# A change to a kernel

A Trainium2 kernel in raw Bass. Each change is traced through the code before it is run; then its result is given, and at the end why.

## The inputs

From the reference program:

~~~python
kernel_name = 'mk_macaron_d1_jaxref_r2_87d737'
~~~

The reference program's inputs, by name, type and shape:

~~~text
L0_attn_x: float32 [2, 4096, 512]
L0_attn_Wq: float32 [512, 512]
L0_attn_Wk: float32 [512, 512]
L0_attn_Wv: float32 [512, 512]
L0_attn_Wo: float32 [512, 512]
L0_attn_bo: float32 [512]
L0_ffn_attn_mask: bool [2048, 2048]
L0_ffn_Wg: float32 [512, 16]
L0_ffn_Wq: float32 [16, 512, 64]
L0_ffn_bq: float32 [16, 64]
L0_ffn_Wkv: float32 [16, 512, 128]
L0_ffn_bkv: float32 [16, 128]
L0_ffn_Wo: float32 [16, 64, 512]
L0_ffn_bo: float32 [512]
L0_ffn_ln_g: float32 [512]
L0_ffn_ln_b: float32 [512]
~~~

## The kernel

This version passes the check below. Parts that the changes do not touch are left out, as marked.

~~~python
from contextlib import ExitStack
import concourse.bass as bass
from concourse import mybir
P = 128
BATCH, LEN, E = 2, 4096, 512
H, D = 16, 32
QUADS = P // D
GROUPS = E // P
C = 128
CHUNKS = LEN // C
DA = D + 1
TOK = BATCH * C
EPS = 1e-5
# ... lines 14 to 25 left out
HI, LO = 0, 1
# ... lines 27 to 33 left out
class Signal:
    def __init__(self, sem, per, by=1, base=0):
        self.sem, self.per, self.by, self.base = sem, per, by, base
    def upto(self, i, k=0):
        return self.sem, self.at(i, k)
    def at(self, i, k=0):
        return i * (self.per * self.by) + (self.base + self.by * (k + 1))
def build(nc, x, Wq, Wk, Wv, Wo, attn_bo, ln_g, ln_b, out):
    with ExitStack() as ctx:
# ... lines 43 to 48 left out
        def sig(name, per, by=1, base=0):
            return Signal(sem(name), per, by, base)
# ... lines 51 to 56 left out
        neg_half = sb("neg_half", [P, BATCH])
# ... lines 58 to 78 left out
        stat2 = sb("stat2", [P, BATCH, 2])
        var0 = sb("var0", [P, BATCH])
        var1 = sb("var1", [P, BATCH])
        var2 = sb("var2", [P, BATCH])
        rstd0 = sb("rstd0", [P, BATCH])
        rstd1 = sb("rstd1", [P, BATCH])
        rstd2 = sb("rstd2", [P, BATCH])
# ... lines 86 to 95 left out
        AM = sb("AM", [P, 4, E])
        A = sb("A", [P, BATCH, 2, GROUPS, E], F16)
# ... lines 98 to 109 left out
        Y = sb("Y", [P, BATCH, E])
# ... lines 111 to 140 left out
        stat2_raw, stat2_done = sig("stat2_raw", 2), sig("stat2_done", 2)
        var0_done, var1_done, var2_done = sig("var0_done", 1), sig("var1_done", 1), sig("var2_done", 1)
        neg_mean_done, offset1_done = sig("neg_mean_done", 1), sig("offset1_done", 1)
        rstd0_done, rstd1_done, rstd2_done = sig("rstd0_done", 1), sig("rstd1_done", 1), sig("rstd2_done", 1)
        x1bo_done = sig("x1bo_done", 1)
        g0_done, g2_done = sig("g0_done", 2), sig("g2_done", 2)
# ... lines 147 to 150 left out
        k_filled, k_exp, k_relu = sig("k_filled", 2), sig("k_exp", 2), sig("k_relu", 2)
        k_phi, k_hi, k_lo, k_spread = sig("k_phi", 2), sig("k_hi", 2), sig("k_lo", 2), sig("k_spread", 2)
        v_filled, v_hi, v_lo = sig("v_filled", 2), sig("v_hi", 2), sig("v_lo", 2)
        x_turned = [sig(f"x_turned{b}", 1, 16) for b in range(BATCH)]
        q_turned = [sig(f"q_turned{b}", 1, 16) for b in range(BATCH)]
        k_turned = [sig(f"k_turned{b}", 1, 16) for b in range(BATCH)]
        attn_turned = [sig(f"attn_turned{b}", 1, 16) for b in range(BATCH)]
# ... lines 158 to 163 stand in the diff
        s_added, s_hi, s_lo = sig("s_added", 2), sig("s_hi", 2), sig("s_lo", 2)
        attn_hi, attn_lo = sig("attn_hi", 2), sig("attn_lo", 2)
        out_filled, x2_done = sig("out_filled", 2), sig("x2_done", 2)
        x2_gained, y_done = sig("x2_gained", 2), sig("y_done", 2)
        y_stored = sig("y_stored", 1, 16)
        steps = CHUNKS
# ... lines 170 to 175 left out
        class Step:
# ... lines 177 to 179 left out
            def chunk(self, ahead):
                return self.t * 2 + (self.r + ahead)
# ... lines 182 to 185 left out
            def has(self, ahead):
                return not self.number or 0 <= self.chunk(ahead) < steps
            def before(self):
                if self.number and self.chunk(0) == -1:
                    return Step(0, steps + 2)
                return Step(self.t, self.r - 1)
        def run(eng, body):
            for s in range(1, 4):
                body(Step(0, s))
# ... lines 195 to 201 stand in the diff
        passed = {e: sem(f"passed_{e}") for e in ("sp", "pool", "dve", "act")}
        def stand(eng, name):
            eng.sem_inc(passed[name], 1)
        block = ctx.enter_context(nc.Block())
        @block.sync
        def _(sp):
            def load_x(i):
                sp.dma_start(X[:, i], x[:, i * C:(i + 1) * C, :].rearrange("b p e -> p b e")).then_inc(x_loaded[i], 16)
            load_x(0)
            sp.dma_start(gain[:], ln_g.rearrange("(a n) -> a n", a=1).to_broadcast([P, E])).then_inc(gain_loaded, 16)
            sp.dma_start(shift[:], ln_b.rearrange("(a n) -> a n", a=1).to_broadcast([P, E])).then_inc(shift_loaded, 16)
            for m in W_ORDER:
                sp.dma_start(wnat[m], weights[m].rearrange("(c p) e -> p c e", p=P)).then_inc(w_loaded[m], 16)
            sp.dma_start(obias[:], attn_bo.rearrange("(a n) -> a n", a=1).to_broadcast([P, E])).then_inc(obias_loaded, 16)
            load_x(1)
            def ops(st):
                s, n, f, back = st.chunk(0), st.chunk(1), st.chunk(2), st.chunk(-1)
                PROJECT, ATTEND, FRONT, FINISH = st.has(1), st.has(0), st.has(2), st.has(-1)
                class Ops:
                    def turn_x(b):
                        if not FRONT:
                            return
                        if PROJECT:
                            sp.wait_ge(*v_filled.upto(n, b))
                            stand(sp, "sp")
                        sp.wait_ge(*x_lo.upto(f, b))
# ... lines 228 to 230 left out
                    def turn_k(b):
                        if not PROJECT:
                            return
                        if FINISH:
                            sp.wait_ge(*sc_filled.upto(back, 4 * b + 3))
                            stand(sp, "sp")
                        sp.wait_ge(*k_lo.upto(n, b))
# ... lines 238 to 242 left out
                    def turn_q(b):
# ... lines 244 to 252 left out
                        sp.wait_ge(*q_spread.upto(n, b))
# ... lines 254 to 256 left out
                    def turn_attn(b):
                        if not ATTEND:
                            return
                        if FINISH:
                            sp.wait_ge(*out_filled.upto(back, b))
                            stand(sp, "sp")
                        sp.wait_ge(*attn_lo.upto(s, b))
# ... lines 264 to 277 left out
            def opening():
                early, first, second = ops(Step(0, -2)), ops(Step(0, -1)), ops(Step(0, 0))
                early.turn_x(0)
                early.turn_x(1)
                first.turn_q(0)
                first.turn_k(0)
                first.turn_x(0)
                first.turn_q(1)
                first.turn_x(1)
                first.turn_k(1)
# ... lines 288 to 294 stand in the diff
            count = [0]
            def link(ins):
                count[0] += 1
                ins.then_inc(pool_step, 1)
                pool.wait_ge(pool_step, count[0])
            g.memset(neg_half[:], -0.5)
# ... lines 301 to 311 left out
            def ops(st):
                s, n, f, back = st.chunk(0), st.chunk(1), st.chunk(2), st.chunk(-1)
                PROJECT, ATTEND, FRONT, FINISH = st.has(1), st.has(0), st.has(2), st.has(-1)
                class Ops:
                    def x1_bias():
# ... lines 317 to 321 left out
                        if FINISH:
                            pool.wait_ge(*x2_done.upto(back, 1))
                        g.tensor_tensor(X1BO[:, st.parity(1)], X1[:],
                                        obias[:].unsqueeze(1).to_broadcast([P, BATCH, E]), ALU.add).then_inc(x1bo_done.sem, 1)
                    def rstd0_of_x():
# ... lines 327 to 332 left out
                        g.tensor_scalar(var0[:], stat0[:, :, 1], 1.0 + EPS, EPS * EPS, ALU.mult, ALU.add).then_inc(var0_done.sem, 1)
                        pool.wait_ge(*var0_done.upto(f))
                        g.tensor_tensor(rstd0[:], var0[:], neg_half[:], ALU.pow).then_inc(rstd0_done.sem, 1)
                    def rstd1_of_x1():
# ... lines 337 to 343 left out
                        g.tensor_scalar(var1[:], stat1[:, :, 1], 1.0, EPS, ALU.mult, ALU.add).then_inc(var1_done.sem, 1)
                        g.tensor_tensor(neg_mean[:], stat1[:, :, 0], minus_one[:], ALU.mult).then_inc(neg_mean_done.sem, 1)
                        pool.wait_ge(*var1_done.upto(f))
                        g.tensor_tensor(rstd1[:], var1[:], neg_half[:], ALU.pow).then_inc(rstd1_done.sem, 1)
                        pool.wait_ge(*neg_mean_done.upto(f))
                        pool.wait_ge(*rstd1_done.upto(f))
                        g.tensor_tensor(offset1[:], neg_mean[:], rstd1[:], ALU.mult).then_inc(offset1_done.sem, 1)
                    def rstd2_of_x2():
                        if not FINISH:
                            return
                        if st.has(-2):
                            pool.wait_ge(*g2_done.upto(st.chunk(-2), 1))
                        pool.wait_ge(*stat2_done.upto(back, 1))
                        stand(pool, "pool")
# ... lines 358 to 365 stand in the diff
                        stand(pool, "pool")
                        am = AM[:, k % 4].rearrange("p (h q) -> p h q", h=QUADS)
                        g.affine_select(out=am, in_=am, compare_op=ALU.is_ge, fill=0.0, base=0,
                                        pattern=[[0, QUADS], [1, C]], channel_multiplier=-1).then_inc(sc_cut.sem, 1)
                    def split_a(b, hg):
# ... lines 371 to 376 stand in the diff
                        if not PROJECT:
                            return
                        pool.wait_ge(*k_hi.upto(n, b))
                        stand(pool, "pool")
                        hi = KN[st.parity(1)][:, b]
                        g.tensor_copy(hi[:, :, K_HI + 1:SLOTS], hi[:, :, K_HI].unsqueeze(2).to_broadcast([P, H, 2, D])).then_inc(k_spread.sem, 1)
                    def spread_q(b):
                        if not PROJECT:
                            return
                        pool.wait_ge(*q_hi.upto(n, b))
                        stand(pool, "pool")
                        g.tensor_copy(QN[:, b, :, Q_LAST], QN[:, b, :, Q_HI]).then_inc(q_spread.sem, 1)
                    def split_s(b):
                        if not (ATTEND and PROJECT):
                            return
                        pool.wait_ge(*s_hi.upto(s, b))
                        pool.wait_ge(*av_filled.upto(s, 2 * b + 1))
                        stand(pool, "pool")
                        g.tensor_tensor(SS[:, b], S[:, b], SC_HI[:, b], ALU.subtract).then_inc(s_lo.sem, 1)
# ... lines 396 to 420 left out
            def opening():
# ... lines 422 to 434 left out
                second.cut(0, 1)
                second.split_a(0, 1)
                second.split_a(0, 2)
                second.cut(0, 3)
                second.split_a(0, 3)
                second.spread_k(0)
                second.cut(1, 1)
# ... lines 442 to 447 stand in the diff
            def square(j, c):
                m = W_ORDER[j]
                act.wait_ge(w_loaded[m], 16)
                if j or c:
                    act.wait_ge(w_summed, j * GROUPS + c)
                a.activation(wsq, wnat[m][:, c], ACT.Square, accum_out=sumsq[:, m, c:c + 1]).then_inc(w_summed, 1)
            def w_half(j, c):
# ... lines 455 to 457 left out
                a.activation(wT[m][:, HI, c], W_BANKS[k][:], ACT.Copy, scale=w_scale[:, m:m + 1]).then_inc(wT_hi, 1)
            def ops(st):
                s, n, f, back = st.chunk(0), st.chunk(1), st.chunk(2), st.chunk(-1)
                PROJECT, ATTEND, FRONT, FINISH = st.has(1), st.has(0), st.has(2), st.has(-1)
                class Ops:
                    def next_x():
# ... lines 464 to 467 left out
                        start = st.chunk(4) * C
                        a.dma_start(X[:, st.parity(4)], x[:, bass.ds(start, C), :].rearrange("b p e -> p b e")).then_inc(x_loaded[st.parity(4)], 16)
                    def store_y():
                        if not FINISH:
                            return
# ... lines 473 to 478 stand in the diff
                        act.wait_ge(*rstd0_done.upto(f))
                        if not PROJECT:
                            act.wait_ge(gain_scaled, 1)
                        else:
                            act.wait_ge(*x_lo.upto(n, b))
                        a.activation(TP[b][:], gain[:], ACT.Identity, bias=1.0, scale=rstd0[:, b:b + 1]).then_inc(g0_done.sem, 1)
# ... lines 485 to 491 stand in the diff
                            act.wait_ge(*x_lo.upto(n, b))
                        else:
                            act.wait_ge(*attn_lo.upto(back, b))
                        a.activation(TP[b][:], gain[:], ACT.Identity, bias=1.0, scale=rstd2[:, b:b + 1]).then_inc(g2_done.sem, 1)
                    def normalise(b):
                        if not FRONT:
                            return
                        act.wait_ge(*offset1_done.upto(f))
                        if ATTEND:
                            act.wait_ge(*attn_lo.upto(s, b))
                        a.activation(TP[b][:], X1[:, b], ACT.Identity, bias=offset1[:, b:b + 1],
                                     scale=rstd1[:, b:b + 1]).then_inc(xn_done.sem, 1)
                    def x_half(b):
                        if not FRONT:
                            return
                        act.wait_ge(*xn_done.upto(f, b))
                        if PROJECT:
                            act.wait_ge(*x_turned[b].upto(n))
                        a.activation(XH[:, b, HI], TP[b][:], ACT.Copy, scale=X_UP).then_inc(x_hi.sem, 1)
                    def exp_relu_k(b):
# ... lines 512 to 520 left out
                    def exp_relu_q(b):
# ... lines 522 to 530 left out
                    def q_half(b):
                        if not PROJECT:
                            return
                        act.wait_ge(*q_phi.upto(n, b))
                        if ATTEND:
                            act.wait_ge(*q_turned[b].upto(s))
                        a.activation(QN[:, b, :, Q_HI:Q_LO], PJ[b].rearrange("p (h d) -> p h d", d=D).unsqueeze(2).to_broadcast([P, H, Q_LO - Q_HI, D]),
                                     ACT.Copy, scale=f_scale[:, 0:1]).then_inc(q_hi.sem, 1)
                    def k_half(b):
                        if not PROJECT:
                            return
                        act.wait_ge(*k_phi.upto(n, b))
                        if FINISH:
                            act.wait_ge(*st_filled.upto(back, 2 * b + 1))
# ... lines 545 to 551 stand in the diff
                        if k >= 4:
                            act.wait_ge(*a_lo.upto(s, k - 4))
                        elif FINISH:
                            act.wait_ge(*a_lo.upto(back, k + 4))
                        a.activation(AM[:, k % 4], SC[hg % 2][:], ACT.Copy, scale=SUM_DOWN).then_inc(sc_copied.sem, 1)
                    def split_a(b, hg):
# ... lines 558 to 564 stand in the diff
                    def v_half(b):
                        if not PROJECT:
                            return
                        act.wait_ge(*v_filled.upto(n, b))
                        if FINISH:
                            act.wait_ge(*av_filled.upto(back, 2 * b + 1))
                            act.wait_ge(*st_filled.upto(back, 2 * b + 1))
                        a.activation(VN[st.parity(1)][:, b, HI, :, 0:D], PJ[b].rearrange("p (h d) -> p h d", h=H),
                                     ACT.Copy, scale=V_SCALE).then_inc(v_hi.sem, 1)
                    def sums(b):
                        if not ATTEND:
                            return
                        act.wait_ge(*av_filled.upto(s, 2 * b + 1))
                        if FINISH:
                            act.wait_ge(*rden_done.upto(back, b))
                        av = AV2[:, :, 0:2 * QUADS * DA].rearrange("p f (h d) -> p f h d", d=DA)
                        a.activation(DEN[:, b], av[:, :, :, D], ACT.Identity, bias=den_eps[:, 0:1]).then_inc(den_done.sem, 1)
                    def attn_half(b):
                        if not ATTEND:
                            return
                        act.wait_ge(*attn_done.upto(s, b))
                        if FINISH:
                            act.wait_ge(*attn_turned[b].upto(back))
                        a.activation(ATTN[:, b, HI], TP[b][:], ACT.Copy, scale=ATTN_UP).then_inc(attn_hi.sem, 1)
                    def s_half(b):
                        if not (ATTEND and PROJECT):
                            return
                        act.wait_ge(*s_added.upto(s, b))
                        if FINISH:
                            act.wait_ge(*s_lo.upto(back, b))
                        a.activation(SC_HI[:, b], S[:, b], ACT.Copy, scale=low_rows[:, 0:1]).then_inc(s_hi.sem, 1)
# ... lines 596 to 636 left out
            def opening():
# ... lines 638 to 701 left out
                second.copy_scores(0, 3)
                second.exp_relu_k(1)
                second.k_half(0)
                second.next_x()
                second.split_a(0, 3)
                second.copy_scores(1, 1)
                second.split_a(1, 0)
# ... lines 709 to 714 stand in the diff
            count = [0]
            def link(ins):
                count[0] += 1
                ins.then_inc(dve_setup, 1)
# ... lines 719 to 726 left out
            def half_gain():
                dve.wait_ge(gain_loaded, 16)
                v.tensor_scalar(gain[:], gain[:], 0.5, None, ALU.mult).then_inc(gain_scaled, 1)
            def half_shift():
                dve.wait_ge(shift_loaded, 16)
                v.tensor_scalar(shift[:], shift[:], 0.5, None, ALU.mult).then_inc(shift_scaled, 1)
            def row_sums(j):
                m = W_ORDER[j]
                dve.wait_ge(w_summed, (j + 1) * GROUPS)
# ... lines 736 to 740 left out
            def scale_w(j):
                m = W_ORDER[j]
                at = slice(m, m + 1)
# ... lines 744 to 747 left out
                v.tensor_scalar(w_scale[:, at], rpow2[:, at], TOP / HALF_EXP, None, ALU.mult).then_inc(w_scaled, 1)
                dve.wait_ge(w_scaled, j + 1)
            def scale_rest(j):
                m = W_ORDER[j]
                at = slice(m, m + 1)
# ... lines 753 to 772 left out
            def ops(st):
                s, n, f, back = st.chunk(0), st.chunk(1), st.chunk(2), st.chunk(-1)
                PROJECT, ATTEND, FRONT, FINISH = st.has(1), st.has(0), st.has(2), st.has(-1)
                class Ops:
# ... lines 777 to 793 left out
                    def front_gain(b):
# ... lines 795 to 798 left out
                        v.scalar_tensor_tensor(TP[b][:], X[:, st.parity(2), b], stat0[:, b, 0:1], TP[b][:],
                                               ALU.subtract, ALU.mult).then_inc(x_gained.sem, 1)
                    def front_x1(b):
# ... lines 802 to 809 left out
                        v.scalar_tensor_tensor(X1[:, b], TP[b][:], stat0[:, b, 0:1], shift[:],
                                               ALU.add, ALU.add).then_inc(x1_done.sem, 1)
# ... lines 812 to 818 left out
                    def front_mean1(b):
# ... lines 820 to 827 left out
                    def x_low(b):
                        if not FRONT:
                            return
                        dve.wait_ge(*x_hi.upto(f, b))
                        v.scalar_tensor_tensor(XH[:, b, LO], TP[b][:], X_UP, XH[:, b, HI],
                                               ALU.mult, ALU.subtract).then_inc(x_lo.sem, 1)
                    def mask(b, hg):
                        if not ATTEND:
# ... lines 836 to 849 stand in the diff
                        dve.wait_ge(*q_relu.upto(n, b))
                        v.scalar_tensor_tensor(PJ[b], PHI[:, 2 + b], 1.0, PJ[b],
                                               ALU.min, ALU.add).then_inc(q_phi.sem, 1)
                    def low_q(b):
                        if not PROJECT:
                            return
                        dve.wait_ge(*q_hi.upto(n, b))
                        v.scalar_tensor_tensor(QN[:, b, :, Q_LO], PJ[b].rearrange("p (h d) -> p h d", d=D), f_scale[:, 0:1],
                                               QN[:, b, :, Q_HI], ALU.mult, ALU.subtract).then_inc(q_lo.sem, 1)
                    def phi_k(b):
                        if not PROJECT:
                            return
                        dve.wait_ge(*k_relu.upto(n, b))
                        v.scalar_tensor_tensor(PHI[:, b], PHI[:, b], 1.0, PJ[b],
                                               ALU.min, ALU.add).then_inc(k_phi.sem, 1)
                    def low_k(b):
                        if not PROJECT:
                            return
                        dve.wait_ge(*k_hi.upto(n, b))
                        v.scalar_tensor_tensor(KN[st.parity(1)][:, b, :, K_LO], PHI[:, b].rearrange("p (h d) -> p h d", d=D), f_scale[:, 1:2],
                                               KN[st.parity(1)][:, b, :, K_HI], ALU.mult, ALU.subtract).then_inc(k_lo.sem, 1)
                    def low_v(b):
                        if not PROJECT:
                            return
                        dve.wait_ge(*v_hi.upto(n, b))
                        v.scalar_tensor_tensor(VN[st.parity(1)][:, b, LO, :, 0:D], PJ[b].rearrange("p (h d) -> p h d", h=H),
                                               V_SCALE, VN[st.parity(1)][:, b, HI, :, 0:D],
                                               ALU.mult, ALU.subtract).then_inc(v_lo.sem, 1)
                    def reciprocals(b):
                        if not ATTEND:
                            return
                        dve.wait_ge(*den_done.upto(s, b))
                        if FINISH:
                            dve.wait_ge(*attn_done.upto(back, b))
                        v.reciprocal(RDEN[:, b], DEN[:, b]).then_inc(rden_done.sem, 1)
                    def quotient(b):
# ... lines 886 to 896 left out
                    def add_s(b):
# ... lines 898 to 905 left out
                    def attn_low(b):
                        if not ATTEND:
                            return
                        dve.wait_ge(*attn_hi.upto(s, b))
                        v.scalar_tensor_tensor(ATTN[:, b, LO], TP[b][:], ATTN_UP, ATTN[:, b, HI],
                                               ALU.mult, ALU.subtract).then_inc(attn_lo.sem, 1)
                    def add_out(b):
# ... lines 913 to 921 left out
                    def out_stats(b):
                        if not ATTEND:
                            return
                        dve.wait_ge(*x2_done.upto(s, b))
                        if FINISH:
                            dve.wait_ge(*stat2_done.upto(back, b))
                        v.bn_stats(raw2[:, b], X2[:, b]).then_inc(stat2_raw.sem, 1)
                    def out_mean(b):
# ... lines 930 to 937 left out
                    def back_gain(b):
                        if not FINISH:
                            return
                        dve.wait_ge(*stat2_done.upto(back, b))
                        dve.wait_ge(*g2_done.upto(back, b))
                        v.scalar_tensor_tensor(TP[b][:], X2[:, b], stat2[:, b, 0:1], TP[b][:],
                                               ALU.subtract, ALU.mult).then_inc(x2_gained.sem, 1)
                    def back_y(b):
                        if not FINISH:
                            return
                        dve.wait_ge(*x2_gained.upto(back, b))
                        if b == 0 and st.has(-2):
                            dve.wait_ge(*y_stored.upto(st.chunk(-2)))
                        v.scalar_tensor_tensor(Y[:, b], TP[b][:], stat2[:, b, 0:1], shift[:],
                                               ALU.add, ALU.add).then_inc(y_done.sem, 1)
# ... lines 953 to 1001 left out
            def opening():
# ... lines 1003 to 1084 left out
                second.mask(0, 2)
                second.phi_k(1)
                second.low_k(0)
                second.mask(1, 0)
                second.front_stats1(0)
                second.front_stats1(1)
                second.mask(1, 2)
# ... lines 1092 to 1097 stand in the diff
            pe.wait_ge(consts_done, 1)
            def w_turn(j, c):
                m, k = W_ORDER[j], j * GROUPS + c
                pe.wait_ge(w_loaded[m], 16)
                if k >= W_REUSE:
                    pe.wait_ge(wT_lo, k - len(spare) + 1)
                for o in range(GROUPS):
# ... lines 1105 to 1114 left out
            def ops(st):
                s, n, f, back = st.chunk(0), st.chunk(1), st.chunk(2), st.chunk(-1)
                PROJECT, ATTEND, FRONT, FINISH = st.has(1), st.has(0), st.has(2), st.has(-1)
# ... lines 1118 to 1124 left out
                class Ops:
                    def project_q(b):
                        if not PROJECT:
                            return
                        if not ATTEND:
                            pe.wait_ge(wT_lo, 2 * GROUPS)
                        pe.wait_ge(*k_phi.upto(n, b))
                        project(0, b, q_filled)
                    def project_k(b):
                        if not PROJECT:
                            return
                        if not ATTEND:
                            pe.wait_ge(wT_lo, GROUPS)
                        pe.wait_ge(*x_turned[b].upto(n))
                        if FINISH:
                            pe.wait_ge(*x2_done.upto(back, b))
# ... lines 1141 to 1143 left out
                    def project_v(b):
                        if not PROJECT:
                            return
                        if not ATTEND:
                            pe.wait_ge(wT_lo, 3 * GROUPS)
                        pe.wait_ge(*q_lo.upto(n, b))
                        project(2, b, v_filled)
                    def scores(b, hg):
                        if not ATTEND:
                            return
                        k = b * GROUPS + hg
                        if hg == 0:
                            if not FINISH:
                                pe.wait_ge(wT_lo, 4 * GROUPS)
# ... lines 1158 to 1165 stand in the diff
                            head = hg * QUADS + h
                            ins = t_.matmul(SC[hg % 2][:, h * C:(h + 1) * C], KS[cur][0:STACK, head, b * C:(b + 1) * C],
                                            QS[cur][0:STACK, head, b * C:(b + 1) * C], start=True, stop=True)
                        ins.then_inc(sc_filled.sem, 1)
# ... lines 1170 to 1176 stand in the diff
                            pe.wait_ge(*s_added.upto(s, 0))
                        elif b == 1:
                            pe.wait_ge(*attn_done.upto(s, 0))
                        elif FINISH:
                            pe.wait_ge(*s_added.upto(back, 1))
                        for j in range(H // 2):
                            head = hf * (H // 2) + j
                            hg, h = divmod(head, QUADS)
# ... lines 1185 to 1191 left out
                    def update(b, hf):
# ... lines 1193 to 1202 left out
                    def project_out(b):
# ... lines 1204 to 1208 left out
                        else:
                            pe.wait_ge(*x2_done.upto(back, b))
# ... lines 1211 to 1242 left out
            def opening():
# ... lines 1244 to 1277 left out
                second.scores(0, 2)
                second.scores(0, 3)
                second.project_k(1)
                second.scores(1, 0)
                second.scores(1, 1)
                second.attend(0, 0)
                second.project_q(0)
# ... lines 1285 to 1290 stand in the diff
    import numpy as _np
    import concourse.bacc as _bacc
    from concourse import mybir as _mybir
    from concourse.bass_utils import run_bass_kernel_spmd as _run
    nc = _bacc.Bacc("TRN2", target_bir_lowering=False, num_devices=1)
# ... lines 1296 to 1307 left out
~~~

## The check

Each version is built for the chip and then run in the instruction-level simulator with its race detector on. The run must end, and the outputs must be finite and agree with the reference within bounds. A version can fail by a data race, a semaphore race, a deadlock, NaN or inf, wrong values, a read of memory that it has not written, or a refusal by the build. The simulator fills memory that was never written with NaN and refuses most reads of bytes that still belong to an earlier tile.

## Change 1, to the kernel above

~~~diff
--- before.py
+++ after.py
@@ -158,6 +158,7 @@
         sc_filled, sc_masked = sig("sc_filled", 8), sig("sc_masked", 4)
         sc_copied, sc_cut = sig("sc_copied", 4), sig("sc_cut", 4)
         a_hi, a_lo = sig("a_hi", 8), sig("a_lo", 8)
+        a_lo_last = sig("a_lo_last", 4)
         av_filled, den_done, rden_done, attn_done = (sig("av_filled", 4), sig("den_done", 2),
                                                      sig("rden_done", 2), sig("attn_done", 2))
         st_filled = sig("st_filled", 4)
@@ -195,7 +196,7 @@
             with eng.Fori(2, steps // 2 - 2) as t:
                 body(Step(t, 0))
                 body(Step(t, 1))
-            for s in range(steps - 4, steps + 2):
+            for s in range(steps - 4, steps - 2):
                 body(Step(0, s))
         def pair_wait(eng, sems, st, ahead, by):
             eng.wait_ge(sems[st.parity(ahead)], st.pair(ahead, by))
@@ -288,7 +289,25 @@
                 second.turn_k(0)
             opening()
             run(sp, body)
-            sp.wait_ge(y_stored.sem, y_stored.at(steps - 1))
+            def closing():
+                fourth, third, second = ops(Step(0, steps - 3)), ops(Step(0, steps - 2)), ops(Step(0, steps - 1))
+                fourth.turn_q(0)
+                fourth.turn_attn(0)
+                fourth.turn_q(1)
+                fourth.turn_attn(1)
+                fourth.turn_x(0)
+                fourth.turn_x(1)
+                fourth.turn_k(1)
+                third.turn_k(0)
+                third.turn_q(0)
+                third.turn_attn(0)
+                third.turn_q(1)
+                third.turn_attn(1)
+                third.turn_k(1)
+                second.turn_attn(0)
+                second.turn_attn(1)
+            closing()
+            sp.wait_ge(y_stored.sem, y_stored.at(steps - 1, 1))
         @block.gpsimd
         def _(pool):
             g = nc.gpsimd
@@ -358,8 +377,15 @@
                         g.tensor_scalar(var2[:], stat2[:, :, 1], 1.0 + EPS, EPS * EPS, ALU.mult, ALU.add).then_inc(var2_done.sem, 1)
                         pool.wait_ge(*var2_done.upto(back))
                         g.tensor_tensor(rstd2[:], var2[:], neg_half[:], ALU.pow).then_inc(rstd2_done.sem, 1)
+                    def rstd2_of_tile(b):
+                        if b == 0 and st.has(-2):
+                            pool.wait_ge(*g2_done.upto(st.chunk(-2), 1))
+                        pool.wait_ge(*stat2_done.upto(back, b))
+                        g.tensor_scalar(var2[:, b:b + 1], stat2[:, b, 1:2], 1.0 + EPS, EPS * EPS, ALU.mult, ALU.add).then_inc(var2_done.sem, 1)
+                        pool.wait_ge(*var2_done.upto(back, b))
+                        g.tensor_tensor(rstd2[:, b:b + 1], var2[:, b:b + 1], neg_half[:, b:b + 1], ALU.pow).then_inc(rstd2_done.sem, 1)
                     def cut(b, hg):
-                        if not ATTEND:
+                        if not (ATTEND and PROJECT):
                             return
                         k = b * GROUPS + hg
                         pool.wait_ge(*sc_copied.upto(s, k // 2))
@@ -371,6 +397,8 @@
                         if not ATTEND:
                             return
                         k = b * GROUPS + hg
+                        if not PROJECT and hg % 2:
+                            return
                         pool.wait_ge(*a_hi.upto(s, k))
                         g.tensor_tensor(A[:, b, LO, hg], AM[:, k % 4], A[:, b, HI, hg], ALU.subtract).then_inc(a_lo.sem, 1)
                     def spread_k(b):
@@ -442,6 +470,46 @@
                 second.split_a(1, 0)
             opening()
             run(pool, body)
+            def closing():
+                fourth, third, second, last = ops(Step(0, steps - 3)), ops(Step(0, steps - 2)), ops(Step(0, steps - 1)), ops(Step(0, steps))
+                fourth.cut(1, 3)
+                fourth.spread_q(0)
+                fourth.split_a(1, 1)
+                fourth.split_a(1, 2)
+                fourth.split_a(1, 3)
+                fourth.spread_q(1)
+                fourth.rstd1_of_x1()
+                third.cut(0, 1)
+                fourth.spread_k(1)
+                third.split_a(0, 0)
+                third.split_a(0, 1)
+                third.split_a(0, 2)
+                third.x1_bias()
+                third.cut(0, 3)
+                third.rstd2_of_x2()
+                fourth.split_s(0)
+                third.split_a(0, 3)
+                third.cut(1, 1)
+                third.split_a(1, 0)
+                third.spread_k(0)
+                fourth.split_s(1)
+                third.cut(1, 3)
+                third.spread_q(0)
+                third.split_a(1, 1)
+                third.split_a(1, 2)
+                third.split_a(1, 3)
+                third.spread_q(1)
+                third.spread_k(1)
+                second.split_a(0, 0)
+                second.split_a(0, 2)
+                second.rstd2_of_x2()
+                third.split_s(0)
+                second.split_a(1, 0)
+                third.split_s(1)
+                second.split_a(1, 2)
+                last.rstd2_of_tile(0)
+                last.rstd2_of_tile(1)
+            closing()
         @block.scalar
         def _(act):
             a = nc.scalar
@@ -473,6 +541,9 @@
                         act.wait_ge(*y_done.upto(back, 1))
                         stand(act, "act")
                         a.dma_start(out[:, bass.ds(back * C, C), :].rearrange("b p e -> p b e"), Y[:]).then_inc(y_stored.sem, 16)
+                    def store_tile(b):
+                        act.wait_ge(*y_done.upto(back, b))
+                        a.dma_start(out[b, bass.ds(back * C, C), :], Y[:, b]).then_inc(y_stored.sem, 16)
                     def front_scale(b):
                         if not FRONT:
                             return
@@ -485,7 +556,7 @@
                     def back_scale(b):
                         if not FINISH:
                             return
-                        act.wait_ge(*rstd2_done.upto(back))
+                        act.wait_ge(*rstd2_done.upto(back, 0 if ATTEND else b))
                         if FRONT:
                             act.wait_ge(*x1_done.upto(f, b))
                         elif PROJECT:
@@ -545,7 +616,7 @@
                         a.activation(KN[st.parity(1)][:, b, :, K_HI], PHI[:, b].rearrange("p (h d) -> p h d", d=D),
                                      ACT.Copy, scale=f_scale[:, 1:2]).then_inc(k_hi.sem, 1)
                     def copy_scores(b, hg):
-                        if not ATTEND:
+                        if not (ATTEND and PROJECT):
                             return
                         k = b * GROUPS + hg
                         act.wait_ge(*sc_filled.upto(s, k))
@@ -558,7 +629,10 @@
                         if not ATTEND:
                             return
                         k = b * GROUPS + hg
-                        act.wait_ge(*(sc_cut if hg % 2 else sc_masked).upto(s, k // 2))
+                        if PROJECT:
+                            act.wait_ge(*(sc_cut if hg % 2 else sc_masked).upto(s, k // 2))
+                        else:
+                            act.wait_ge(*sc_masked.upto(s, k))
                         if hg == 0 and FINISH:
                             act.wait_ge(*av_filled.upto(back, 2 * b + 1))
                         a.activation(A[:, b, HI, hg], AM[:, k % 4], ACT.Copy).then_inc(a_hi.sem, 1)
@@ -709,6 +783,81 @@
                 second.exp_relu_q(0)
             opening()
             run(act, body)
+            def closing():
+                fourth, third, second, last = ops(Step(0, steps - 3)), ops(Step(0, steps - 2)), ops(Step(0, steps - 1)), ops(Step(0, steps))
+                fourth.copy_scores(1, 3)
+                fourth.back_scale(1)
+                fourth.sums(0)
+                fourth.q_half(0)
+                fourth.split_a(1, 1)
+                fourth.split_a(1, 2)
+                fourth.exp_relu_q(1)
+                fourth.split_a(1, 3)
+                fourth.attn_half(0)
+                fourth.q_half(1)
+                fourth.sums(1)
+                fourth.v_half(0)
+                fourth.normalise(0)
+                fourth.attn_half(1)
+                fourth.k_half(1)
+                fourth.x_half(0)
+                fourth.v_half(1)
+                third.copy_scores(0, 1)
+                fourth.normalise(1)
+                fourth.x_half(1)
+                third.copy_scores(0, 3)
+                third.split_a(0, 0)
+                fourth.store_y()
+                third.split_a(0, 1)
+                third.split_a(0, 2)
+                fourth.s_half(0)
+                fourth.s_half(1)
+                third.exp_relu_k(0)
+                third.split_a(0, 3)
+                third.k_half(0)
+                third.back_scale(0)
+                third.copy_scores(1, 1)
+                third.exp_relu_k(1)
+                third.split_a(1, 0)
+                third.exp_relu_q(0)
+                third.copy_scores(1, 3)
+                third.back_scale(1)
+                third.sums(0)
+                third.q_half(0)
+                third.split_a(1, 1)
+                third.split_a(1, 2)
+                third.exp_relu_q(1)
+                third.split_a(1, 3)
+                third.attn_half(0)
+                third.q_half(1)
+                third.sums(1)
+                third.v_half(0)
+                third.attn_half(1)
+                third.k_half(1)
+                third.v_half(1)
+                second.split_a(0, 0)
+                third.store_y()
+                second.split_a(0, 1)
+                second.split_a(0, 2)
+                third.s_half(0)
+                third.s_half(1)
+                second.split_a(0, 3)
+                second.back_scale(0)
+                second.split_a(1, 0)
+                second.back_scale(1)
+                second.sums(0)
+                second.split_a(1, 1)
+                second.split_a(1, 2)
+                second.split_a(1, 3)
+                second.attn_half(0)
+                second.sums(1)
+                second.attn_half(1)
+                second.store_y()
+                last.back_scale(0)
+                last.back_scale(1)
+                last.store_tile(0)
+                last.store_tile(1)
+            closing()
         @block.vector
         def _(dve):
             v = nc.vector
@@ -836,14 +985,22 @@
                             return
                         k = b * GROUPS + hg
                         dve.wait_ge(*sc_filled.upto(s, k))
-                        if k >= 4:
+                        if k >= 4 and PROJECT:
                             dve.wait_ge(*a_lo.upto(s, k - 4))
+                        elif k >= 4:
+                            dve.wait_ge(*(a_lo_last.upto(0, hg // 2) if hg % 2 else a_lo.upto(s, hg // 2)))
                         elif FINISH:
                             dve.wait_ge(*a_lo.upto(back, k + 4))
                         v.tensor_tensor(AM[:, k % 4].rearrange("p (h q) -> p h q", h=QUADS),
                                         SC[hg % 2][:].rearrange("p (h q) -> p h q", h=QUADS),
                                         causal[:].unsqueeze(1).to_broadcast([P, QUADS, C]),
                                         ALU.mult).then_inc(sc_masked.sem, 1)
+                    def split_a(b, hg):
+                        if not ATTEND or PROJECT or hg % 2 == 0:
+                            return
+                        k = b * GROUPS + hg
+                        dve.wait_ge(*a_hi.upto(s, k))
+                        v.tensor_tensor(A[:, b, LO, hg], AM[:, k % 4], A[:, b, HI, hg], ALU.subtract).then_inc(a_lo_last.sem, 1)
                     def phi_q(b):
                         if not PROJECT:
                             return
@@ -1092,6 +1249,100 @@
                 second.phi_q(0)
             opening()
             run(dve, body)
+            def closing():
+                fourth, third, second, last = ops(Step(0, steps - 3)), ops(Step(0, steps - 2)), ops(Step(0, steps - 1)), ops(Step(0, steps))
+                fourth.back_y(0)
+                fourth.reciprocals(0)
+                fourth.quotient(0)
+                fourth.front_mean1(0)
+                fourth.low_q(0)
+                fourth.front_mean1(1)
+                fourth.phi_q(1)
+                fourth.add_s(0)
+                fourth.attn_low(0)
+                fourth.back_gain(1)
+                fourth.low_q(1)
+                fourth.back_y(1)
+                fourth.reciprocals(1)
+                fourth.quotient(1)
+                fourth.low_v(0)
+                fourth.attn_low(1)
+                fourth.low_k(1)
+                third.mask(0, 0)
+                fourth.x_low(0)
+                fourth.low_v(1)
+                third.mask(0, 2)
+                fourth.x_low(1)
+                fourth.add_s(1)
+                fourth.add_out(0)
+                fourth.add_out(1)
+                fourth.out_stats(0)
+                fourth.out_stats(1)
+                fourth.out_mean(0)
+                fourth.out_mean(1)
+                third.phi_k(0)
+                third.mask(1, 0)
+                third.back_gain(0)
+                third.low_k(0)
+                third.mask(1, 2)
+                third.phi_k(1)
+                third.phi_q(0)
+                third.back_y(0)
+                third.reciprocals(0)
+                third.quotient(0)
+                third.low_q(0)
+                third.phi_q(1)
+                third.add_s(0)
+                third.attn_low(0)
+                third.back_gain(1)
+                third.low_q(1)
+                third.back_y(1)
+                third.reciprocals(1)
+                third.quotient(1)
+                third.low_v(0)
+                third.attn_low(1)
+                third.low_k(1)
+                second.mask(0, 0)
+                second.mask(0, 1)
+                third.low_v(1)
+                second.mask(0, 2)
+                second.mask(0, 3)
+                second.split_a(0, 1)
+                second.split_a(0, 3)
+                third.add_s(1)
+                third.add_out(0)
+                third.add_out(1)
+                third.out_stats(0)
+                third.out_stats(1)
+                third.out_mean(0)
+                third.out_mean(1)
+                second.mask(1, 0)
+                second.mask(1, 1)
+                second.back_gain(0)
+                second.mask(1, 2)
+                second.mask(1, 3)
+                second.split_a(1, 1)
+                second.split_a(1, 3)
+                second.back_y(0)
+                second.reciprocals(0)
+                second.quotient(0)
+                second.attn_low(0)
+                second.back_gain(1)
+                second.back_y(1)
+                second.reciprocals(1)
+                second.quotient(1)
+                second.attn_low(1)
+                second.add_out(0)
+                second.add_out(1)
+                second.out_stats(0)
+                second.out_stats(1)
+                second.out_mean(0)
+                second.out_mean(1)
+                last.back_gain(0)
+                last.back_y(0)
+                last.back_gain(1)
+                last.back_y(1)
+            closing()
         @block.tensor
         def _(pe):
             t_ = nc.tensor
@@ -1158,8 +1409,10 @@
                             pe.wait_ge(*k_turned[b].upto(s))
                             pe.wait_ge(*q_turned[b].upto(s))
                         reader = sc_copied if hg % 2 else sc_masked
-                        if k >= 2:
+                        if k >= 2 and PROJECT:
                             pe.wait_ge(*reader.upto(s, k // 2 - 1))
+                        elif k >= 2:
+                            pe.wait_ge(*sc_masked.upto(s, k - 2))
                         elif FINISH:
                             pe.wait_ge(*reader.upto(back, 3))
                         for h in range(QUADS):
@@ -1170,7 +1423,11 @@
                     def attend(b, hf):
                         if not ATTEND:
                             return
-                        pe.wait_ge(*a_lo.upto(s, b * GROUPS + 2 * hf + 1))
+                        if PROJECT:
+                            pe.wait_ge(*a_lo.upto(s, b * GROUPS + 2 * hf + 1))
+                        else:
+                            pe.wait_ge(*a_lo.upto(s, 2 * b + hf))
+                            pe.wait_ge(*a_lo_last.upto(0, 2 * b + hf))
                         if FINISH and hf == 0:
                             pe.wait_ge(*s_lo.upto(back, b))
                         if b == 1 and PROJECT:
@@ -1285,6 +1542,60 @@
                 second.scores(1, 2)
             opening()
             run(pe, body)
+            def closing():
+                fourth, third, second = ops(Step(0, steps - 3)), ops(Step(0, steps - 2)), ops(Step(0, steps - 1))
+                fourth.scores(1, 3)
+                fourth.attend(0, 1)
+                fourth.project_q(1)
+                fourth.update(0, 0)
+                fourth.update(0, 1)
+                fourth.project_v(0)
+                fourth.attend(1, 0)
+                fourth.attend(1, 1)
+                fourth.project_v(1)
+                third.scores(0, 0)
+                third.scores(0, 1)
+                fourth.project_out(0)
+                third.scores(0, 2)
+                third.scores(0, 3)
+                fourth.update(1, 0)
+                fourth.update(1, 1)
+                fourth.project_out(1)
+                third.project_k(0)
+                third.project_k(1)
+                third.scores(1, 0)
+                third.scores(1, 1)
+                third.project_q(0)
+                third.scores(1, 2)
+                third.attend(0, 0)
+                third.scores(1, 3)
+                third.attend(0, 1)
+                third.project_q(1)
+                third.update(0, 0)
+                third.update(0, 1)
+                third.project_v(0)
+                third.attend(1, 0)
+                third.attend(1, 1)
+                third.project_v(1)
+                second.scores(0, 0)
+                second.scores(0, 1)
+                third.project_out(0)
+                second.scores(0, 2)
+                second.scores(0, 3)
+                third.update(1, 0)
+                third.update(1, 1)
+                third.project_out(1)
+                second.scores(1, 0)
+                second.scores(1, 1)
+                second.scores(1, 2)
+                second.attend(0, 0)
+                second.scores(1, 3)
+                second.attend(0, 1)
+                second.attend(1, 0)
+                second.attend(1, 1)
+                second.project_out(0)
+                second.project_out(1)
+            closing()
 _INS = ['L0_attn_x', 'L0_attn_Wq', 'L0_attn_Wk', 'L0_attn_Wv', 'L0_attn_Wo', 'L0_attn_bo', 'L0_ffn_ln_g', 'L0_ffn_ln_b']
 _OUTS = [((BATCH, LEN, E), 'float32')]
 def kernel(**inputs):
~~~

### Trace

1. Hunks, in order.
 - New semaphore `a_lo_last`, per 4.
 - `run` now ends its tail at `steps - 3` (29) instead of 33; `CHUNKS` = 4096/128 = 32.
 - SP: a `closing` with turn_* calls; the final wait becomes `y_stored.at(31, 1)`.
 - Pool: `rstd2_of_tile(b)` on `var2`, `rstd2`, `var2_done`, `rstd2_done`; `cut` needs PROJECT; `split_a` skips odd hg when not PROJECT; `closing`.
 - ACT: `store_tile(b)` on `Y`, `out`, `y_stored`; `back_scale` waits on `rstd2_done` with index b in the last step; `copy_scores` needs PROJECT; `split_a` waits on `sc_masked.upto(s, k)` when not PROJECT; `closing`.
 - DVE: `mask` waits change for k >= 4; new `split_a` writes `A[:, b, LO, hg]` and increments `a_lo_last`; `closing`.
 - PE: `scores` and `attend` waits change when not PROJECT; `closing`.

2. Guards of the closing steps. `fourth` is step 29: f = 31, n = 30, all guards true. `third` is step 30: f = 32, so FRONT is false; n = 31, so PROJECT is true. `second` is step 31: n = 32, so PROJECT is false; ATTEND and FINISH are true. `last` is step 32: only FINISH is true, back = 31.

3. Does the store count add up? Chunks 0..30 give 31 × 16 = 496. `store_tile` twice gives 528. `at(31, 1)` = 31·16 + 32 = 528. `last.back_y(0)` waits for `y_stored` at chunk 30, which is 496, and both tile stores come only after `y_done` of chunk 31, so no tile store can fill that count. With the two tile stores in flight, the shared semaphore is read only at its full total, so partial increments do no harm. This closes.

4. `rstd2_of_tile`: before it, `var2_done` stands at 31 (one for each of chunks 0..30). `upto(31, 0)` = 32 and `upto(31, 1)` = 33, one increment each. `neg_half[:, b:b + 1]` and `stat2[:, b, 1:2]` are both [P, 1], in SBUF, legal for GpSimd. `rstd2` is overwritten after `g2_done.upto(30, 1)`, waited at b == 0. `back_scale` in step 32 has ATTEND false, so it waits for 32 or 33. Consistent.

5. Score path of chunk 31. `sc_masked` stands at 31·4 = 124; DVE masks all k = 0..7 and brings it to 125..132. `scores` k >= 2 waits on `sc_masked.upto(31, k - 2)`, the reader of the same `SC[k % 2]`. k = 0 and 1 wait on `reader.upto(30, 3)`, mask and copy of the previous chunk. The banks are ordered.

6. `AM` slots. Mask k = 4..7 waits for the low split of k - 4: odd hg on `a_lo_last` 1 and 2, even hg on `a_lo` 249 and 250 (base 31·8 = 248, Pool splits only hg 0 and 2). The low split itself waited on `a_hi`, so the ACT read is done too. `attend(b, hf)` waits for `a_lo` 249 + 2b + hf and `a_lo_last` 2b + hf + 1, which matches groups 2hf and 2hf + 1. Counts hold.

7. The DVE now waits on ACT through `a_hi`, a wait it did not have. Does the queue order of the two engines agree? DVE order in `closing`:
 `second.mask(0, 2)`, `second.mask(0, 3)`, `second.split_a(0, 1)`, `second.split_a(0, 3)`, `third.add_s(1)`.
 ACT order:
 `second.split_a(0, 1)`, `second.split_a(0, 2)`, `third.s_half(0)`, `third.s_half(1)`, `second.split_a(0, 3)`.

8. The DVE side. `second.split_a(0, 3)`: ATTEND true, PROJECT false, hg odd, so it is emitted. It runs `dve.wait_ge(*a_hi.upto(s, k))` with s = 31, k = 3, value 248 + 4 = 252. ACT makes eight `a_hi` increments per chunk in order, so 252 comes only from ACT's `second.split_a(0, 3)`. After `split_a(0, 2)` the semaphore stands at 251.

9. The ACT side. Is `third.s_half(1)` perhaps skipped? Its guard is `if not (ATTEND and PROJECT)`; step 30 has chunk(1) = 31 < 32, so it is emitted. It runs `act.wait_ge(*s_added.upto(s, b))` with s = 30, b = 1, value 30·2 + 2 = 62. `s_added` is `sig("s_added", 2)`, two per chunk. The body of `add_s` is left out, but its name, its per-chunk count and its two calls, b = 0 and b = 1, fit one increment each. Up to `third.add_s(0)` the count is 61; the 62nd belongs to `third.add_s(1)`.

10. Where does `third.add_s(1)` stand? On DVE, after `second.split_a(0, 3)`. So DVE waits for `a_hi` 252 before it can reach `add_s(1)`, and ACT waits for `s_added` 62 before it can reach the split that gives 252. The Trainium skill (PSUM page) states that the ScalarE and VectorE queues are strict FIFO, and a wait on each stream holds what follows it. Neither can pass the other.

11. Could another engine break the ring? Pool's `second` split of hg 2 increments `a_lo`, not `a_hi`; PE increments neither. Nothing printed in Pool, PE or SP raises `a_hi` or `s_added`.

12. Is the same ring present one step earlier? `fourth.s_half(1)` stands before `third.split_a(0, 3)` on ACT too, but for step 30 the DVE `split_a` is not called and Pool does the low splits. DVE reaches `fourth.add_s(1)` after `third.mask(0, 2)`, which needs `sc_filled` and the previous chunk's `a_lo`. No ring there. The ring is new with the last step's DVE low split.

13. Does the run get that far? Before it, DVE `second.mask(0, 3)` needs `scores(0, 3)`, which needs mask k = 1; PE has it ahead of `third.update(1, 0)`. `third.low_v(1)` needs `v_half(1)`, ahead on ACT. `third.store_y` needs `y_done` of chunk 29, ahead on DVE. `third.s_half(0)` needs `add_s(0)`, ahead on DVE. Nothing printed blocks sooner. Some waits of `project_out` and `update` are left out.

14. Weighing. Buffers, counts and final totals fit, and no unordered access appears in the printed lines. The ring between `second.split_a(0, 3)` on DVE and `third.s_half(1)` on ACT holds on every schedule, since both streams are fixed. The forecast is a hang near the end of the run, with DVE waiting on `a_hi` and ACT on `s_added`.

Verdict before the run: it deadlocks (chance of passing: 3 in 100).

### Result

The version deadlocked.

~~~text
DeadlockException: Deadlock detected!
simulate(): machine quiescent with 14 timeline(s) still parked — deadlock:
  Core 0: DVE waits for ACT, ACT waits for DVE.
  The program has branches, so an instruction said to be still to come may never run.
  Core 0: DVE is stuck at I-4207 (TensorTensor, kernel.py:1003): a_hi (Sem176) is 251 and must be >= 252. ACT I-2736 (Activation, kernel.py:638) would add 1, but comes 2 instructions after I-2733, where ACT is stuck; 4 more instructions would add to it.
  Core 0: ACT is stuck at I-2733 (EventSemaphore, just before kernel.py:669): s_added (Sem184) is 61 and must be >= 62. DVE I-4211 (TensorScalarPtr, kernel.py:1061) would add 1, but comes 2 instructions after I-4207, where DVE is stuck.
  Core 0: SP is stuck at I-587 (EventSemaphore, just before kernel.py:266): attn_lo (Sem188) is 62 and must be >= 63. DVE I-4262 (TensorScalarPtr, kernel.py:1067) would add 1, but comes 34 instructions after I-4207, where DVE is stuck; 1 more instruction would add to it.
  Core 0: PE is stuck at I-7860 (Matmult, kernel.
~~~

## Trying a fix

Steps 7 to 10 found this ring. DVE at I-4207 is `second.split_a(0, 3)`, needing `a_hi` 252 against 251; ACT at I-2733 is `third.s_half(1)`, needing `s_added` 62 against 61. DVE must issue `third.add_s(1)` before that split, as nothing in `add_s` is likely to need it.

~~~diff
--- before.py
+++ after.py
@@ -1309,6 +1309,6 @@
                 second.mask(0, 3)
                 second.split_a(0, 1)
+                third.add_s(1)
                 second.split_a(0, 3)
-                third.add_s(1)
                 third.add_out(0)
                 third.add_out(1)
~~~

`add_s(1)` brings `s_added` to 62, ACT passes both `s_half` calls and raises `a_hi` to 252, and DVE then splits. PE has `third.update(1, 0)` and `third.update(1, 1)` behind `second.scores(0, 3)`, which needs only masks already issued. No count changes. The later splits of batch 1 show no similar ring. The risk lies in left-out waits of `add_s`, `update` and `project_out`, or a race that the hang hid. Chance of passing: 88 in 100.

The patched version passed the check.

The run confirms that swapping the two DVE calls cures the ring; the patched version was not run on a chip. It gives up only the chance to run `second.split_a(0, 3)` before `third.add_s(1)`. "DVE must issue" is too strong: by the printed orders ACT could instead issue `second.split_a(0, 3)` before `third.s_half(1)`, though that order was not run. The views on `add_s` and `update` rested partly on left-out lines.

## Why change 1 failed

The rule comes from the code and the message, with the Trainium skill's PSUM page stating that ScalarE and VectorE queues are strict FIFO: a wait holds everything behind it, so a ring across two fixed orders never opens. Before the change Pool did every low split, and DVE did not wait on `a_hi` for one. A chip would hang too, since both orders are fixed in the program (not run).

The trace in hindsight. The forecast was right. Steps 7 to 10 decided it, and they hold: they set the two queue orders side by side and found the counts that the message gives. Step 9 inferred one increment per `add_s` call from left-out lines; the message names the DVE instruction that would add 1 and so settles it for `third.add_s(1)`. Step 13 left the unseen waits of `project_out` and `update` open; the first run reached this ring, and the patched version ran to its end. The counts of steps 3 to 6 recompute, and the patched version keeps those lines.

To carry over. When work moves to another engine and adds a wait there, list what both engines issue around it: the awaited instruction must not stand behind a wait that can be met only after a later instruction of the waiting engine, directly or through a third engine.
